# A change to a kernel

A Trainium2 kernel in raw Bass. Each change is traced through the code before it is run; then its result is given, and at the end why.

## The inputs

From the reference program:

~~~python
kernel_name = 'mk_macaron_d2_jaxref_r8_91cf25'
~~~

The reference program's inputs, by name, type and shape:

~~~text
L0_attn_x: float32 [2, 1024, 128]
L0_attn_Wq: float32 [128, 128]
L0_attn_bq: float32 [128]
L0_attn_Wk: float32 [128, 128]
L0_attn_bk: float32 [128]
L0_attn_Wv: float32 [128, 128]
L0_attn_bv: float32 [128]
L0_attn_Wo: float32 [128, 128]
L0_attn_bo: float32 [128]
L0_ffn_wi_w: float32 [512, 128]
L0_ffn_wo_w: float32 [128, 512]
L0_ffn_lora_As: float32 [8, 16, 128]
L0_ffn_lora_Bs: float32 [8, 512, 16]
L0_ffn_top_k_indices: int32 [2]
L0_ffn_top_k_values: float32 [2]
L1_attn_Wq: float32 [128, 128]
L1_attn_bq: float32 [128]
L1_attn_Wk: float32 [128, 128]
L1_attn_bk: float32 [128]
L1_attn_Wv: float32 [128, 128]
L1_attn_bv: float32 [128]
L1_attn_Wp: float32 [128, 128]
L1_attn_bp: float32 [128]
L1_ffn_weight: float32 [128, 128]
~~~

## The kernel

This version passes the check below. Parts that the changes do not touch are left out, as marked.

~~~python
import numpy as np
from contextlib import ExitStack, contextmanager
import concourse.bass as bass
from concourse import mybir
P = 128
BATCH, SEQ, HID = 2, 1024, 128
HEADS, HD = 16, 8
TILES = BATCH * SEQ // P
QT_TILES = SEQ // P
HB = BATCH * HEADS
FF, EXPERTS, RANK, TOPK = 512, 8, 16, 2
FC = FF // P
KEEP = int(SEQ * (1.0 - 0.9))
EPS = 1e-5
BIG = 2.0 ** 100
LOWEST = -3.0e38
CROWS = 9 * HD
ZROWS, YROWS = CROWS + 3, CROWS + 6
Z_START = 1.31
AIM1, AIM2 = 93, 91
DENSITY = 180.0
NSORT = 24
SEGS = 8
ISQ = float(1.0 / np.sqrt(np.float32(HD)))
C_ID, C_UP, C_HEAD, C_MASK = 0, 128, 256, 384
C_HSEL = C_MASK + 896
C_EXP = C_HSEL + HEADS
C_SEL0 = C_EXP + 1
C_SEL1 = C_SEL0 + 18
C_IOTA = C_SEL1 + 9
C_ROPE = C_IOTA + NSORT + 1
C_ALL = C_ROPE + 2 * SEQ
def shape_constants():
    c = np.zeros((P, C_ALL), np.float32)
    r = np.arange(P)
    c[:, C_ID:C_ID + P] = np.eye(P)
    c[:, C_UP:C_UP + P] = r[None, :] > r[:, None]
    c[:, C_HEAD:C_HEAD + P] = (r[:, None] // HD == r[None, :] // HD) / SEQ
    c[:, C_MASK:C_MASK + 896] = r[:, None] > np.arange(896)[None, :] - 384
    c[:, C_HSEL:C_HSEL + HEADS] = (r[:, None] // HD == np.arange(HEADS)[None, :]) / SEQ
    c[:, C_EXP] = r // RANK
    for d in range(HD + 1):
# ... lines 43 to 52 left out
    inv = (1.0 / np.float32(10000.0) ** (np.arange(half, dtype=np.float32) * np.float32(2.0) / np.float32(HD))).astype(np.float32)
    ang = np.arange(SEQ, dtype=np.float32)[:, None] * inv[None, :]
    freq = (r % HD) // 2
    c[:, C_ROPE:C_ROPE + SEQ] = np.cos(ang).T[freq]
    c[:, C_ROPE + SEQ:] = np.sin(ang).T[freq] * np.where(r % 2 == 0, -1.0, 1.0)[:, None]
    return c
def macaron_kernel(nc, consts, x_in, wq0, wk0, wv0, wo0, rows0, cols0, wi, wo_ff, lora_a, lora_b, idx, val,
                   wq1, wk1, wv1, wo1, rows1, cols1, wq1s, wk1s, wt, qs, ks, out):
    f32, bf, i32 = mybir.dt.float32, mybir.dt.bfloat16, mybir.dt.int32
    ALU, ACT, AX = mybir.AluOpType, mybir.ActivationFunctionType, mybir.AxisListType
    ctx = ExitStack()
    with ctx:
        def sb(name, shape, dt=f32):
            return ctx.enter_context(nc.sbuf_tensor(name, shape, dt))
        def sem(name):
            return ctx.enter_context(nc.semaphore(name))
        x = sb("x", [P, TILES, HID])
        ao = sb("ao", [P, TILES, HID])
        cst = sb("cst", [P, C_ALL])
        ident = cst[:, C_ID:C_ID + P]
# ... lines 73 to 75 left out
        maskb = sb("maskb", [P, 896], bf)
        ones = sb("ones", [P, P])
        w0 = sb("w0", [P, 3, P]); w1 = sb("w1", [P, 3, P])
        w1s = sb("w1s", [P, 2, P])
# ... lines 80 to 83 left out
        wi_sb = sb("wi_sb", [P, FF]); wo_sb = sb("wo_sb", [P, FC, P])
        idx_sb = sb("idx_sb", [P, TOPK], i32); idxf = sb("idxf", [P, TOPK]); esel = sb("esel", [P, TOPK])
        val_sb = sb("val_sb", [P, TOPK])
        wk_ff = sb("wk_ff", [P, TOPK, FF])
        wt_sb = sb("wt_sb", [P, P]); wtern = sb("wtern", [P, P]); wneg = sb("wneg", [P, P])
        wabs = sb("wabs", [P, 1]); wscale = sb("wscale", [P, 3])
        stat = sb("stat", [P, TILES, 6]); ln = sb("ln", [P, 6, TILES])
        eps = sb("eps", [P, 1])
        h = sb("h", [P, 2, 4, P]); hT = sb("hT", [P, 2, 4 * P])
        relu0 = sb("relu0", [P, 2, 4 * P]); relu1 = sb("relu1", [P, 2, 4 * P]); mix = sb("mix", [P, FC, 4 * P])
        qk_t = sb("qk_t", [P, 2, 4 * P]); res1 = sb("res1", [P, 2, 4 * P])
        rot = sb("rot", [P, 2, 4 * P])
        parts = sb("parts", [P, 2, 3, 4 * P], bf)
        qb = sb("qb", [P, TILES, HID], bf)
        qtok = sb("qtok", [P, TILES, HID], bf)
        kf = sb("kf", [P, 4, P])
        vf = sb("vf", [P, TILES, HID]); vres = sb("vres", [P, TILES, HID])
        vp = sb("vp", [P, 3, TILES, HID], bf)
        krow = sb("krow", [1, 2, P]); kcol = sb("kcol", [P, 1]); cov = sb("cov", [P, 144], bf)
        qc = sb("qc", [P, HID])
        mu = sb("mu", [P, TILES, HEADS]); sd = sb("sd", [P, TILES, HEADS]); par = sb("par", [P, 4, TILES, HEADS])
        QT = sb("QT", [P, 4, SEQ], bf); KT = sb("KT", [P, 4, SEQ], bf)
        pst = sb("pst", [P, 2, 4, QT_TILES])
        vg = sb("vg", [P, 2, QT_TILES, 32]); vu = sb("vu", [P, 2, QT_TILES, 32], bf)
        rmax = sb("rmax", [P, 2, QT_TILES]); cs = sb("cs", [P, 2, 2])
        t1 = sb("t1", [P, 2]); off2 = sb("off2", [P, 2]); cnt = sb("cnt", [P, QT_TILES])
        junk = sb("junk", [P, SEQ], bf); ind = sb("ind", [P, 2, SEQ], bf)
        cand = sb("cand", [P, QT_TILES, SEGS * 8]); cand2 = sb("cand2", [P, 2, SEGS * 8])
        srt = sb("srt", [P, QT_TILES, NSORT + 1])
        sel = sb("sel", [P, QT_TILES, NSORT + 1]); sm = sb("sm", [P, 12, QT_TILES])
        tm = sb("tm", [P, QT_TILES, 2]); tmr = sb("tmr", [P, 2, QT_TILES, 2])
        tmp = sb("tmp", [P, QT_TILES, 2, 3], bf); tmT = sb("tmT", [48, P], bf)
        em = sb("em", [P, 2, QT_TILES]); badc = sb("badc", [P, 1]); badi = sb("badi", [1, 1], i32)
        nb = sb("nb", [P, 2, 512], bf); G = sb("G", [P, 2, 512]); osb = sb("osb", [P, 512])
        fin = sb("fin", [P, 2, QT_TILES, 9]); frec = sb("frec", [P, QT_TILES])
        mark = sb("mark", [1, 2])
        fw = sb("fw", [P, SEQ]); fm = sb("fm", [P, 8])
        ps = ctx.enter_context(nc.psum_tensor("ps", [P, 8, 512], f32))
        const_in = sem("const_in")
        x_in_done = sem("x_in_done")
        out_done = sem("out_done")
        passed = sem("passed")
        dve_seq = sem("dve_seq")
        pool_seq = sem("pool_seq")
        prep_done = sem("prep_done")
        ffw_psum = sem("ffw_psum")
        ffw_done = sem("ffw_done")
        tern_psum = sem("tern_psum")
# ... lines 132 to 172 left out
        bad_ready = sem("bad_ready")
        bad_psum = sem("bad_psum")
        bad_int = sem("bad_int")
        fb_s = sem("fb_s")
        fb_read = sem("fb_read")
# ... lines 178 to 210 left out
        FB_READ_0 = 1
# ... lines 212 to 215 left out
        BAD_READY_0 = 1
        def settled(eng):
            eng.sem_inc(passed, 1)
        class Seq:
            def __init__(self, eng, counter):
                self.eng, self.s, self.n, self.k = eng, counter, 0, 0
            def link(self, ins, plain=False):
                self.n, self.k = self.n + 1, self.k + 1
                ins.then_inc(self.s, 1)
                self.eng.wait_ge(self.s, self.n)
                if plain:
                    settled(self.eng)
            @contextmanager
            def loop(self, count, per):
                start, k = self.n, self.k
                with self.eng.Fori(0, count) as i:
                    self.n = start + i * per
                    yield i
                assert self.k - k == per, (self.k - k, per)
                self.n, self.k = start + count * per, k + per * count
# ... lines 236 to 244 left out
        def cn(layer, hb, i):
            return base_n[layer] + hb * QT_TILES + i
        def cn2(layer, hb, c):
            return base_n2[layer] + hb * len(halves[layer]) + c
        def ch(layer, hb):
            return layer * HB + hb
        def over_heads(eng, layer, step):
            step(0, 0, None)
            with eng.Fori(0, (HB - 2) // 2) as i:
                step(i * 2 + 1, 1, i * 2)
                step(i * 2 + 2, 0, i * 2 + 1)
            step(HB - 1, 1, HB - 2)
            step(None, 0, HB - 1)
        def loaded(eng, layer, hb, p):
            if not (isinstance(hb, int) and hb < 0):
                eng.wait_ge((qk_loaded0, qk_loaded1)[p], 288 * (layer * HB // 2 + (hb - p) // 2 + 1))
        def bank(i):
            return ps[:, i, :]
        def SA(i):
            return ps[:, 2 * (i % 2):2 * (i % 2) + 2, :].rearrange("p a b -> p (a b)")
        ZB, LB, OB, XB = 4, 5, 6, 7
# ... lines 266 to 287 left out
                def load(hb, p):
                    slot = ch(layer, hb) % 4
                    for i in range(3):
                        for j in range(3):
                            for dst, scr, part in ((QT, qs, i), (KT, ks, j)):
                                r0 = HD * (3 * i + j)
                                sp.dma_start(dst[r0:r0 + HD, slot, :],
                                             scr[hb // HEADS, part, bass.ds((hb % HEADS) * HD, HD), :]
                                             ).then_inc((qk_loaded0, qk_loaded1)[p], 16)
                load(0, 0)
                def step(hA, p, hB):
                    if hA is None:
                        return
                    if not (isinstance(hA, int) and hA == HB - 1):
                        sp.wait_ge(l_ready, L_READY_0 + cn2(layer, hA - 2, 0))
                        loaded(sp, layer, hA - 1, 1 - p)
                        load(hA + 1, 1 - p)
                    sp.wait_ge(tm_copied, ch(layer, hA) + 1)
                    for t in range(QT_TILES):
                        sp.dma_start(QT[CROWS:YROWS, ch(layer, hA) % 4, t * P:(t + 1) * P],
                                     tmT[6 * t:6 * t + 6, :]).then_inc(tm_loaded, 16)
# ... lines 309 to 312 left out
        STAGES = [("ffn", 0, 0), ("qkv", 0, None), ("proj", 0, 1), ("ffn", 1, 2),
                  ("tern", 0, 3), ("qkv", 1, None), ("proj", 1, 4), ("tern", 1, 5)]
        LN_OF = {0: 0, 1: 1, 3: 2, 4: 3, 5: 4, 7: 5}
        X_BEFORE = {0: 0, 1: 1, 3: 2, 4: 3, 5: 4, 7: 5}
        def groups(eng, seq, per, body):
            if seq is None:
                with eng.Fori(0, 2) as b:
                    for half in range(2):
                        body(b, half)
            else:
                with seq.loop(2, per) as b:
                    for half in range(2):
                        body(b, half)
        def attention_of(s):
            return {1: 0, 5: 1}.get(s)
        @block.gpsimd
        def _(pool):
            for counter, start in (
# ... lines 331 to 333 left out
                    (s_free, S_FREE_0), (n_ready, N_READY_0), (exp_ready, EXP_READY_0), (pv_done, PV_DONE_0),
                    (fb_read, FB_READ_0), (o_copied, O_COPIED_0), (fin_psum, FIN_PSUM_0), (fin_done, FIN_DONE_0),
                    (tm_loaded, TM_LOADED_0), (bad_ready, BAD_READY_0),
            ):
                pool.sem_inc(counter, start)
            pool.wait_ge(prep_done, 1)
            for layer in range(2):
                if layer == 0:
                    pool.wait_ge(par_ready, 1)
                pool.wait_ge(v_ready, layer + 1)
                def step(hA, p, hB):
                    if hA is None:
                        return
                    b, hd = hA // HEADS, hA % HEADS
                    tl = bass.ds(b * QT_TILES, QT_TILES)
                    if layer == 0:
                        for k in range(4):
                            ins = nc.gpsimd.tensor_copy(pst[:, p, k, :].rearrange("p (t a) -> p t a", a=1),
                                                        par[:, k, tl, bass.ds(hd, 1)])
                        ins.then_inc(pst_ready, 1)
                    pool.wait_ge(pv_done, PV_DONE_0 + cn2(layer, hA - 1, 0))
                    nc.gpsimd.tensor_copy(vg[:, p, :, 0:HD], vf[:, tl, bass.ds(hd * HD, HD)]).then_inc(staged, 1)
                    if layer == 0:
                        for part in range(3):
                            nc.gpsimd.tensor_copy(vu[:, p, :, part * HD:(part + 1) * HD],
                                                  vp[:, part, tl, bass.ds(hd * HD, HD)]).then_inc(staged, 1)
                        for i in range(QT_TILES):
                            pool.wait_ge(c0_done, hA * QT_TILES + i + 1)
                            settled(pool)
                            nc.gpsimd.tensor_scalar(t1[:, i % 2:i % 2 + 1], cs[:, 0, i % 2:i % 2 + 1], pst[:, p, 1, i:i + 1],
                                                    pst[:, p, 2, i:i + 1], ALU.mult, ALU.add).then_inc(t1_ready, 1)
                            nc.gpsimd.tensor_scalar(off2[:, i % 2:i % 2 + 1], cs[:, 0, i % 2:i % 2 + 1], pst[:, p, 1, i:i + 1],
                                                    pst[:, p, 3, i:i + 1], ALU.mult, ALU.add).then_inc(pool_seq, 1)
                            pool.wait_ge(pool_seq, hA * QT_TILES + i + 1)
                            pool.wait_ge(c1_done, hA * QT_TILES + i + 1)
                            pool.wait_ge(bad_ready, BAD_READY_0 + hA)
                            settled(pool)
                            nc.gpsimd.tensor_scalar(srt[:, i, 0:1], cs[:, 1, i % 2:i % 2 + 1], pst[:, p, 1, i:i + 1],
                                                    off2[:, i % 2:i % 2 + 1], ALU.mult, ALU.add).then_inc(t2_ready, 1)
                over_heads(pool, layer, step)
        @block.scalar
        def _(act):
            def layer_norm(s):
                n = LN_OF[s]
                act.wait_ge(var_ready, n + 1)
                nc.scalar.activation(ln[:, 2, :], ln[:, 1, :], ACT.Sqrt, bias=eps[:]).then_inc(sd_ready, 1)
            def stage(s):
                kind, c, xo = STAGES[s]
                def body(b, half):
                    g = b * 2 + half
                    gg = 4 * s + g
                    act.wait_ge(hT_psum, gg + 1)
                    nc.scalar.activation(hT[:, half, :], bank(XB), ACT.Copy).then_inc(hT_ready, 1)
# ... lines 387 to 392 left out
                    if kind == "qkv":
                        kg = c * 4 + g
                        for t in range(4):
                            act.wait_ge(tok_psum, kg * 4 + t + 1)
                            tile = bass.ds(g * 4 + t, 1)
                            bk = bank(4 + t % 2)
                            if c == 0:
# ... lines 400 to 407 left out
                if kind == "qkv" and c == 0:
                    act.wait_ge(sd2_var, 1)
                    nc.scalar.activation(sd[:], sd[:], ACT.Sqrt).then_inc(sd2_ready, 1)
            def attention(layer):
                def exps(hB, cs_):
                    for c in cs_:
                        n2 = cn2(layer, hB, c)
                        act.wait_ge(l_ready, L_READY_0 + n2 + 1)
                        act.wait_ge(pv_done, PV_DONE_0 + n2 - 1)
                        nc.scalar.activation(G[:, c % 2, :], bank(LB), ACT.Exp).then_inc(exp_ready, 1)
                        if c == len0:
                            copy_o(hB, 0)
                def copy_o(hB, qb):
                    k = 2 * ch(layer, hB) + qb
                    act.wait_ge(pv_done, PV_DONE_0 + cn2(layer, hB, len(halves[layer]) if qb else len0))
                    act.wait_ge(fin_psum, FIN_PSUM_0 + k)
                    nc.scalar.activation(osb[:], bank(OB), ACT.Copy).then_inc(o_copied, 1)
                len0 = sum(1 for q, k in halves[layer] if q == 0)
                def step(hA, p, hB):
# ... lines 427 to 429 left out
                    if hB is not None and layer == 0:
                        act.wait_ge(mx_ready, hB + 1)
                        nc.scalar.activation(em[:, pB, :], sm[:, 6 + pB, :], ACT.Exp, scale=-1.0).then_inc(em_ready, 1)
                    for i in range(QT_TILES):
                        cs_ = sched[layer][i] if hB is not None else []
                        if layer == 0 and hA is not None:
                            n = hA * QT_TILES + i
                            act.wait_ge(rmax_done, n + 1)
                            nc.scalar.activation(junk[:], SA(i), ACT.Sign, bias=pst[:, p, 0, i:i + 1], scale=-1.0,
                                                 accum_out=cs[:, 0, i % 2:i % 2 + 1]).then_inc(c0_done, 1)
                        exps(hB, cs_[:1])
                        if layer == 0 and hA is not None:
                            act.wait_ge(t1_ready, n + 1)
                            act.wait_ge(c0_done, n + 1)
                            nc.scalar.activation(junk[:], SA(i), ACT.Sign, bias=t1[:, i % 2:i % 2 + 1], scale=-1.0,
                                                 accum_out=cs[:, 1, i % 2:i % 2 + 1]).then_inc(c1_done, 1)
                        exps(hB, cs_[1:])
                    if hA is not None:
                        act.wait_ge(tm_psum, ch(layer, hA) + 1)
                        act.wait_ge(tm_loaded, TM_LOADED_0 + 128 * ch(layer, hA))
                        nc.scalar.activation(tmT[:], bank(LB)[0:48, 0:64].bitcast(bf), ACT.Copy).then_inc(tm_copied, 1)
                    if hB is not None:
                        copy_o(hB, 1)
# ... lines 453 to 461 left out
        def _(pe):
            mm = nc.tensor.matmul
            def stage(s):
                kind, c, xo = STAGES[s]
                def body(b, half):
# ... lines 467 to 475 left out
                    if xo is not None:
                        yy = 4 * xo + g
                        Y = bank(4 + half)
                        pe.wait_ge(x_ready, X_READY_0 + yy - 1)
                    if kind == "ffn":
                        def down(fc):
                            pe.wait_ge(mix_ready, MIX_READY_0 + (c * 4 + g) * FC + fc + 1)
                            for t in range(4):
                                ins = mm(Y[:, t * P:(t + 1) * P], mix[:, fc, t * P:(t + 1) * P], wo_sb[:, fc, :],
                                         start=(fc == 0 and t == 0), stop=(fc == FC - 1), skip_group_check=True)
                            return ins
# ... lines 487 to 504 left out
                    if kind == "qkv":
# ... lines 506 to 513 left out
                        for t in range(4):
# ... lines 515 to 517 left out
                            mm(o, ones[0:1, :], brow[0:1, c, lo:3, :], start=True, stop=False)
                            mm(o, hT[:, half, t * P:(t + 1) * P], w[:, lo:3, :], start=False, stop=True).then_inc(tok_psum, 1)
                        if c == 0:
                            pe.wait_ge(kf_ready, 4 * (g + 1))
# ... lines 522 to 541 left out
            def attention(layer):
# ... lines 543 to 559 left out
                def final(hB, qb_):
                    k = 2 * ch(layer, hB) + qb_
                    pe.wait_ge(o_copied, O_COPIED_0 + k + 1)
                    if qb_ == 0:
                        pe.wait_ge(fin_done, FIN_DONE_0 + ch(layer, hB))
                    w = 18 if layer == 0 else 9
                    cc = C_SEL0 if layer == 0 else C_SEL1
                    for t in range(4):
                        q = qb_ * 4 + t
                        ins = mm(bank(XB)[:, q * 18:q * 18 + w], osb[:, t * P:(t + 1) * P], cst[:, cc:cc + w],
                                 start=True, stop=True)
                    ins.then_inc(fin_psum, 1)
                def half_step(hB, p, c, slot):
# ... lines 573 to 575 left out
                    if layer == 0:
# ... lines 577 to 581 left out
                        pe.wait_ge(n_ready, N_READY_0 + n2 + 1)
                        mm(bank(LB), negbig[:], nb[:, c % 2, :], start=False, stop=True).then_inc(l_ready, 1)
                    else:
                        pe.wait_ge(exp_ready, EXP_READY_0 + n2)
# ... lines 586 to 594 left out
                def push_down(hA, i):
                    pe.wait_ge(ind_ready, hA * QT_TILES + i + 1)
                    for b2 in range(2):
                        ins = mm(bank(2 * (i % 2) + b2), negbig[:], ind[:, i % 2, b2 * 512:(b2 + 1) * 512],
                                 start=False, stop=True, skip_group_check=True)
                    ins.then_inc(masked, 1)
                def step(hA, p, hB):
                    pB = 1 - p
                    if hA is not None:
                        slotA = ch(layer, hA) % 4
                        loaded(pe, layer, hA, p)
                    if hB is not None:
                        slotB = ch(layer, hB) % 4
                    for i in range(QT_TILES):
                        if hA is not None:
# ... lines 610 to 612 left out
                            pe.wait_ge(s_free, S_FREE_0 + n - 1)
                            width = SEQ if layer == 0 else (i + 1) * P
                            for b2 in range(2):
                                w = min(512, width - 512 * b2)
                                if w > 0:
                                    ins = mm(bank(2 * (i % 2) + b2)[:, 0:w], QT[0:CROWS, slotA, i * P:(i + 1) * P],
                                             KT[0:CROWS, slotA, b2 * 512:b2 * 512 + w], start=True, stop=True)
                            if layer == 1:
                                ins = mm(bank(2 * (i % 2) + i // 4)[:, (i % 4) * P:(i % 4 + 1) * P], negbig[:], upb[:],
                                         start=False, stop=True, skip_group_check=True)
                            ins.then_inc(s_ready, 1)
                        for c in (sched[layer][i] if hB is not None else []):
                            if c == 0:
                                pe.wait_ge(staged, 4 * (hB + 1) if layer == 0 else 4 * HB + hB + 1)
                                pe.wait_ge(tm_loaded, TM_LOADED_0 + 128 * (ch(layer, hB) + 1))
                            half_step(hB, pB, c, slotB)
                            if c == (10 if layer == 0 else 6):
                                final(hB, 0)
                    if hB is not None:
                        product(hB, pB, nh - 1)
                    if hA is not None:
                        if layer == 0:
                            push_down(hA, QT_TILES - 1)
                        if hB is not None:
                            pe.wait_ge(exp_ready, EXP_READY_0 + cn2(layer, hB, nh))
                        if layer == 0:
                            pe.wait_ge(bad_ready, BAD_READY_0 + hA + 1)
                            mm(bank(LB)[0:1, 0:1], badc[:], ones[:, 0:1], start=True, stop=True).then_inc(bad_psum, 1)
                            pe.wait_ge(bad_int, hA + 1)
                            settled(pe)
                            bad = pe.value_load(badi[0:1, 0:1], min_val=0, max_val=P * QT_TILES)
                            with pe.If(bad > 0):
                                with pe.Fori(0, QT_TILES) as t:
                                    pe.wait_ge(fb_read, FB_READ_0 + hA * QT_TILES + t)
                                    for b2 in range(2):
                                        ins = mm(bank(b2), QT[0:CROWS, slotA, bass.ds(t * P, P)],
                                                 KT[0:CROWS, slotA, b2 * 512:(b2 + 1) * 512], start=True, stop=True)
                                    ins.then_inc(fb_s, 1)
                            with pe.Else():
                                pe.sem_inc(fb_s, QT_TILES)
                        pe.wait_ge(tm_ready, ch(layer, hA) + 1)
                        settled(pe)
                        nc.tensor.transpose(bank(LB)[0:48, 0:64].bitcast(bf), tmp[:].rearrange("p t w r -> p (t w r)"),
                                            identb[:]).then_inc(tm_psum, 1)
                        pe.wait_ge(tm_copied, ch(layer, hA) + 1)
                    if hB is not None:
                        final(hB, 1)
                over_heads(pe, layer, step)
            pe.wait_ge(prep_done, 1)
            for k in range(TOPK):
                for fc in range(FC):
                    mm(bank(k)[:, fc * P:(fc + 1) * P], wi_sb[:, fc * P:(fc + 1) * P], ident, start=True, stop=False)
                    ins = mm(bank(k)[:, fc * P:(fc + 1) * P], la[:], lbs[:, k, fc * P:(fc + 1) * P], start=False, stop=True)
            ins.then_inc(ffw_psum, 1)
            mm(bank(2)[:, 0:1], ones[:], wabs[:], start=True, stop=True).then_inc(tern_psum, 1)
            pe.wait_ge(ffw_done, 2)
            for s in range(len(STAGES)):
# ... lines 670 to 673 left out
        def _(dve):
            V = nc.vector
            seq = Seq(dve, dve_seq)
            link = seq.link
            dve.wait_ge(const_in, 16 * 22)
            link(V.tensor_copy(identb[:], ident))
            link(V.tensor_scalar(negbig[:], ident, -BIG, None, ALU.mult))
            link(V.tensor_copy(upb[:], cst[:, C_UP:C_UP + P]))
            link(V.tensor_copy(maskb[:], cst[:, C_MASK:C_MASK + 896]))
            link(V.memset(ones[:], 1.0))
            link(V.memset(eps[:], EPS))
            link(V.memset(KT[:], 1.0))
            link(V.memset(QT[:], 0.0))
            link(V.memset(vg[:], 0.0))
            link(V.memset(vg[:, :, :, HD:HD + 1], 1.0))
# ... lines 689 to 708 left out
            LINKS = {("ffn", 0): 0, ("ffn", 1): 0, ("proj", 0): 0, ("proj", 1): 0, ("tern", 0): 0, ("tern", 1): 0,
                     ("qkv", 0): 35, ("qkv", 1): 26}
            def layer_norm(s):
# ... lines 712 to 722 left out
                link(V.tensor_scalar(ln[:, 1, :], ln[:, 1, :], 1.0 / HID, None, ALU.mult))
                V.scalar_tensor_tensor(ln[:, 1, :], ln[:, 3, :], 0.25, ln[:, 1, :], ALU.mult, ALU.add).then_inc(var_ready, 1)
                dve.wait_ge(sd_ready, n + 1)
                link(V.reciprocal(ln[:, 4, :], ln[:, 2, :]))
                link(V.scalar_tensor_tensor(ln[:, 5, :], ln[:, 0, :], -0.5, ln[:, 4, :], ALU.mult, ALU.mult))
            def stage(s):
                kind, c, xo = STAGES[s]
                def make_h(g, half):
                    gg = 4 * s + g
                    dve.wait_ge(hT_ready, HT_READY_0 + gg - 1)
                    for t in range(4):
                        tile = bass.ds(g * 4 + t, 1)
                        o = h[:, half, t, :].rearrange("p (a d) -> p a d", a=1)
                        if kind == "proj":
                            ins = V.tensor_copy(o, ao[:, tile, :])
                        else:
                            ins = V.tensor_scalar(o, x[:, tile, :], ln[:, 4, tile], ln[:, 5, tile], ALU.mult, ALU.add)
                    ins.then_inc(h_ready, 1)
                def split(w):
                    a = qk_t[:, w, :]
                    r = res1[:, w, :]
                    link(V.tensor_copy(parts[:, w, 0, :], a))
                    link(V.tensor_tensor(r, a, parts[:, w, 0, :], ALU.subtract))
                    link(V.tensor_copy(parts[:, w, 1, :], r))
                    link(V.tensor_tensor(r, r, parts[:, w, 1, :], ALU.subtract))
                    V.tensor_copy(parts[:, w, 2, :], r).then_inc(part_ready, 1)
                def body(b, half):
# ... lines 750 to 753 left out
                    if kind == "ffn":
                        for fc in range(FC):
# ... lines 756 to 762 left out
                            V.scalar_tensor_tensor(mix[:, fc, :], relu0[:, fc % 2, :], val_sb[:, 0:1], relu1[:, fc % 2, :],
                                                   ALU.mult, ALU.add).then_inc(mix_ready, 1)
                    if xo is not None:
                        dve.wait_ge(y_psum, Y_PSUM_0 + yy + 1)
                        xt = x[:, bass.ds(g * 4, 4), :]
                        V.scalar_tensor_tensor(xt, bank(4 + half).rearrange("p (a d) -> p a d", a=4),
                                               1.0 if kind == "proj" else 0.5, xt, ALU.mult, ALU.add).then_inc(x_ready, 1)
                    if kind == "qkv":
                        kg = c * 4 + g
                        dve.wait_ge(part_stored, PART_STORED_0 + 32 * kg)
                        for w in range(2):
                            dve.wait_ge(qk_psum, 2 * kg + w + 1)
                            if c == 0:
                                V.tensor_scalar(qk_t[:, w, :], bank(w), bcol[:, w:w + 1], ISQ if w == 0 else 1.0,
                                                ALU.add, ALU.mult).then_inc(qk_read, 1)
                                dve.wait_ge(qk_read, QK_READ_0 + 2 * kg + w + 1)
                            else:
                                cos = cst[:, C_ROPE + half * 512:C_ROPE + half * 512 + 512]
                                sin = cst[:, C_ROPE + SEQ + half * 512:C_ROPE + SEQ + half * 512 + 512]
                                link(V.scalar_tensor_tensor(qk_t[:, w, :], bank(w), bcol[:, 2 + w:3 + w], cos, ALU.add, ALU.mult))
                                V.scalar_tensor_tensor(rot[:, w, :], bank(2 + w), bcol[:, 4 + w:5 + w], sin, ALU.add,
                                                       ALU.mult).then_inc(qk_read, 1)
                                dve.wait_ge(qk_read, QK_READ_0 + 2 * kg + w + 1)
                                link(V.tensor_tensor(qk_t[:, w, :], qk_t[:, w, :], rot[:, w, :], ALU.add))
                                if w == 0:
                                    link(V.tensor_scalar(qk_t[:, w, :], qk_t[:, w, :], ISQ, None, ALU.mult))
                            split(w)
                            if c == 0 and w == 0:
                                V.tensor_copy(qb[:, bass.ds(g * 4, 4), :],
                                              parts[:, 0, 0, :].rearrange("p (a d) -> p a d", a=4)).then_inc(qb_ready, 1)
                        if c == 0 and half == 1:
                            dve.wait_ge(kf_used, KF_USED_0 + g + 1)
                            link(V.tensor_copy(krow[0:1, 0, :], bank(2)[0:1, 0:P]))
                            link(V.tensor_copy(kcol[:], bank(3)[:, 0:1]))
                            V.tensor_scalar(krow[0:1, 1, :], krow[0:1, 0, :], -1.0 / SEQ, None, ALU.mult).then_inc(cov_row, 1)
                            dve.wait_ge(cov_full, b + 1)
                            link(V.tensor_tensor(cov[:, 0:P], bank(6)[:, 0:P], cst[:, C_HEAD:C_HEAD + P], ALU.mult))
                            V.tensor_scalar(cov[:, P:P + HEADS], cst[:, C_HSEL:C_HSEL + HEADS], kcol[:], None,
                                            ALU.mult).then_inc(cov_ready, 1)
                            for t in range(QT_TILES):
                                j = b * QT_TILES + t
                                bk = bank(2 + t % 2)
                                tile = bass.ds(j, 1)
                                dve.wait_ge(stat_psum, j + 1)
                                link(V.tensor_tensor(qc[:].rearrange("p (a d) -> p a d", a=1),
                                                     bk[:, 0:P].rearrange("p (a d) -> p a d", a=1), qtok[:, tile, :], ALU.mult))
                                V.tensor_copy(mu[:, tile, :], bk[:, P:P + HEADS].rearrange("p (a d) -> p a d", a=1)).then_inc(stat_read, 1)
                                link(V.tensor_reduce(sd[:, tile, :].rearrange("p a d -> p (a d)"), qc[:].rearrange("p (h d) -> p h d", d=HD), AX.X, ALU.add))
                groups(dve, seq, LINKS[kind, c], body)
                if kind == "qkv":
                    dve.wait_ge(tok_read, TOK_READ_0 + 16 * (c + 1))
                    if c == 0:
                        V.tensor_scalar(sd[:], sd[:], 1e-12, None, ALU.max).then_inc(sd2_var, 1)
                        dve.wait_ge(stat_read, STAT_READ_0 + TILES)
                        dve.wait_ge(sd2_ready, 1)
                        link(V.scalar_tensor_tensor(par[:, 0], sd[:], Z_START, mu[:], ALU.mult, ALU.add))
                        link(V.tensor_scalar(par[:, 1], sd[:], -0.5 / DENSITY, None, ALU.mult))
                        link(V.scalar_tensor_tensor(par[:, 2], sd[:], (SEQ / 2 - AIM1) / DENSITY, par[:, 0], ALU.mult, ALU.add))
                        V.scalar_tensor_tensor(par[:, 3], sd[:], (SEQ / 2 - AIM2) / DENSITY, par[:, 2], ALU.mult,
                                               ALU.add).then_inc(par_ready, 1)
                        link(V.tensor_copy(vp[:, 0], vf[:]))
                        link(V.tensor_tensor(vres[:], vf[:], vp[:, 0], ALU.subtract))
                        link(V.tensor_copy(vp[:, 1], vres[:]))
                        link(V.tensor_tensor(vres[:], vres[:], vp[:, 1], ALU.subtract))
                        link(V.tensor_copy(vp[:, 2], vres[:]))
                    V.memset(mark[:], 0.0).then_inc(v_ready, 1)
            def attention(layer):
                before = seq.k
                def below(hB, c):
                    n2 = cn2(0, hB, c)
                    dve.wait_ge(z_ready, n2 + 1)
                    dve.wait_ge(pv_done, PV_DONE_0 + n2 - 1)
                    V.tensor_scalar(nb[:, c % 2, :], bank(ZB), 0.0, None, ALU.is_lt).then_inc(n_ready, 1)
                def sort(hA, i):
                    dve.wait_ge(masked, hA * QT_TILES + i + 1)
                    settled(dve)
                    for sg in range(SEGS):
                        w = SEQ // SEGS
                        ins = V.max(cand[:, i, sg * 8:sg * 8 + 8], SA(i)[:, sg * w:(sg + 1) * w])
                    ins.then_inc(s_free, 1)
                    dve.wait_ge(s_free, S_FREE_0 + hA * QT_TILES + i + 1)
                    settled(dve)
                    link(V.max(srt[:, i, 1:9], cand[:, i, :]), plain=True)
                    link(V.match_replace(cand2[:, 0, :], srt[:, i, 1:9], cand[:, i, :], LOWEST), plain=True)
                    link(V.max(srt[:, i, 9:17], cand2[:, 0, :]), plain=True)
                    link(V.match_replace(cand2[:, 1, :], srt[:, i, 9:17], cand2[:, 0, :], LOWEST), plain=True)
                    link(V.max(srt[:, i, 17:25], cand2[:, 1, :]))
                def select(hA, p):
                    iota = cst[:, C_IOTA:C_IOTA + NSORT + 1]
                    shape = [P, QT_TILES, NSORT + 1]
                    it = iota.rearrange("p (a n) -> p a n", a=1).to_broadcast(shape)
                    at, hi, lo, lm, ok, thr = (sm[:, j, :] for j in range(6))
                    link(V.tensor_scalar(at, cnt[:], -1.0, float(KEEP), ALU.mult, ALU.add))
                    for o in (hi, lo):
                        link(V.tensor_tensor(sel[:], it, at.rearrange("p (t a) -> p t a", a=1).to_broadcast(shape), ALU.is_equal))
                        link(V.tensor_tensor(sel[:], sel[:], srt[:], ALU.mult))
                        link(V.tensor_reduce(o, sel[:], AX.X, ALU.add))
                        if o is hi:
                            link(V.tensor_scalar(at, at, 1.0, None, ALU.add))
                    link(V.tensor_reduce(lm, cand[:].rearrange("p t (s e) -> p t s e", e=8)[:, :, :, 7], AX.X, ALU.max))
                    link(V.tensor_tensor(ok, lo, lm, ALU.is_ge))
                    link(V.scalar_tensor_tensor(ok, at, 1.0, ok, ALU.is_ge, ALU.mult))
                    link(V.scalar_tensor_tensor(ok, at, float(NSORT), ok, ALU.is_le, ALU.mult))
                    link(V.tensor_scalar(ok, ok, -1.0, 1.0, ALU.mult, ALU.add))
                    V.tensor_reduce(badc[:], ok, AX.X, ALU.add).then_inc(bad_ready, 1)
                    dve.wait_ge(bad_psum, hA + 1)
                    V.tensor_copy(badi[:], bank(LB)[0:1, 0:1]).then_inc(bad_int, 1)
                    dve.wait_ge(bad_int, hA + 1)
                    settled(dve)
                    bad = dve.value_load(badi[0:1, 0:1], min_val=0, max_val=P * QT_TILES)
                    rounds = KEEP // 8
                    start = seq.n
                    per = 2 + 2 * rounds + 2
                    with dve.If(bad > 0):
                        with seq.loop(QT_TILES, per) as t:
                            dve.wait_ge(fb_s, hA * QT_TILES + t + 1)
                            V.tensor_copy(fw[:], SA(0)).then_inc(fb_read, 1)
                            dve.wait_ge(fb_read, FB_READ_0 + hA * QT_TILES + t + 1)
                            link(V.memset(fm[:], 0.0), plain=True)
                            with seq.loop(rounds, 2):
                                link(V.max(fm[:], fw[:]), plain=True)
                                link(V.match_replace(fw[:], fm[:], fw[:], LOWEST), plain=True)
                            link(V.max(fm[:], fw[:]))
                            r = KEEP - 8 * rounds
                            link(V.tensor_copy(sm[:, 1, bass.ds(t, 1)], fm[:, r - 1:r]))
                            link(V.tensor_copy(sm[:, 2, bass.ds(t, 1)], fm[:, r:r + 1]))
                    with dve.Else():
                        dve.sem_inc(fb_read, QT_TILES)
                        dve.sem_inc(dve_seq, QT_TILES * per)
                    link(V.tensor_tensor(thr, hi, lo, ALU.add))
                    link(V.tensor_scalar(tm[:, :, 0], thr, -0.5, None, ALU.mult))
                    V.tensor_scalar(sm[:, 6 + p, :], rmax[:, p, :], 0.0, None, ALU.max).then_inc(mx_ready, 1)
                    dve.wait_ge(mx_ready, hA + 1)
                    link(V.scalar_tensor_tensor(tm[:, :, 1], thr, 0.5, sm[:, 6 + p, :], ALU.mult, ALU.subtract))
                def split_rows(hA):
                    link(V.tensor_copy(tmp[:, :, :, 0], tm[:]))
                    link(V.tensor_tensor(tmr[:, 0], tm[:], tmp[:, :, :, 0], ALU.subtract))
                    link(V.tensor_copy(tmp[:, :, :, 1], tmr[:, 0]))
                    link(V.tensor_tensor(tmr[:, 1], tmr[:, 0], tmp[:, :, :, 1], ALU.subtract))
                    ins = V.tensor_copy(tmp[:, :, :, 2], tmr[:, 1])
                    ins.then_inc(tm_ready, 1)
                def finish(hB, p):
# ... lines 905 to 907 left out
                    if layer == 0:
                        dve.wait_ge(em_ready, hB + 1)
                        link(V.tensor_tensor(fin[:, 0], fp[:, :, 9:18],
                                             em[:, p, :].rearrange("p (t a) -> p t a", a=1).to_broadcast([P, QT_TILES, 9]), ALU.mult))
                        ins = V.tensor_tensor(fin[:, 1], fp[:, :, 0:9], fin[:, 0], ALU.add)
                    else:
                        ins = V.tensor_copy(fin[:, 1], fp[:, :, 0:9])
                    ins.then_inc(fin_done, 1)
                    dve.wait_ge(fin_done, FIN_DONE_0 + n + 1)
                    link(V.reciprocal(frec[:], fin[:, 1, :, 8]))
                    b, hd = hB // HEADS, hB % HEADS
                    link(V.tensor_tensor(ao[:, bass.ds(b * QT_TILES, QT_TILES), bass.ds(hd * HD, HD)], fin[:, 1, :, 0:HD],
                                         frec[:].rearrange("p (t a) -> p t a", a=1).to_broadcast([P, QT_TILES, HD]), ALU.mult))
                def step(hA, p, hB):
                    for i in range(QT_TILES):
                        cs_ = sched[layer][i] if hB is not None and layer == 0 else []
                        if hA is not None:
                            n = cn(layer, hA, i)
                            dve.wait_ge(s_ready, n + 1)
                            width = SEQ if layer == 0 else (i + 1) * P
                            ins = V.tensor_reduce(rmax[:, p, i:i + 1], SA(i)[:, 0:width], AX.X, ALU.max)
                            ins.then_inc(rmax_done if layer == 0 else s_free, 1)
                        for c in cs_[:1]:
# ... lines 931 to 962 left out
def kernel(**inputs):
# ... lines 964 to 988 left out
    for name, v in host.items():
        v = np.ascontiguousarray(v)
        arrays["in_" + name] = v
        args[name] = nc.dram_tensor("in_" + name, v.shape, mybir.dt.from_np(v.dtype), kind="ExternalInput").ap()
    for name in ("qs", "ks"):
        args[name] = nc.dram_tensor(name, (BATCH, 3, HID, SEQ), mybir.dt.bfloat16, kind="Internal").ap()
    args["out"] = nc.dram_tensor("out_x", (BATCH * SEQ, HID), mybir.dt.float32, kind="ExternalOutput").ap()
# ... lines 996 to 999 left out
~~~

## The check

Each version is built for the chip and then run in the instruction-level simulator with its race detector on. The run must end, and the outputs must be finite and agree with the reference within bounds. A version can fail by a data race, a semaphore race, a deadlock, NaN or inf, wrong values, a read of memory that it has not written, or a refusal by the build. The simulator fills memory that was never written with NaN and refuses most reads of bytes that still belong to an earlier tile. The race detector takes semaphore waits and drains, with what follows from them, as order. Queue order serves between TensorE's matmuls and transposes, except in the row-tile case below; on another engine it does not order a compute instruction's write after an earlier compute instruction's read, whatever the distance. It also counts as data races, when nothing orders them, two engines on one PSUM bank and 32-partition quadrant, reads included; two matmuls from different row tiles of one tiling mode into one bank and quadrant; and two Pool instructions in which different Q7 cores both read or both write the same 16 partitions, the cores being counted from each operand's start partition. A wait on an engine's compute instruction covers its earlier compute instructions. Most reads of SBUF or PSUM bytes last written under another tensor's name are refused, padding included.

## Change 1, to the kernel above

~~~diff
--- before.py
+++ after.py
@@ -16,9 +16,9 @@
 LOWEST = -3.0e38
 CROWS = 9 * HD
 ZROWS, YROWS = CROWS + 3, CROWS + 6
-Z_START = 1.31
-AIM1, AIM2 = 93, 91
-DENSITY = 180.0
+Z_START = 1.29
+AIM1, AIM2 = 92.5, 90.5
+DENSITY1, DENSITY2 = 190.0, 225.0
 NSORT = 24
 SEGS = 8
 ISQ = float(1.0 / np.sqrt(np.float32(HD)))
@@ -101,9 +101,9 @@
         vp = sb("vp", [P, 3, TILES, HID], bf)
         krow = sb("krow", [1, 2, P]); kcol = sb("kcol", [P, 1]); cov = sb("cov", [P, 144], bf)
         qc = sb("qc", [P, HID])
-        mu = sb("mu", [P, TILES, HEADS]); sd = sb("sd", [P, TILES, HEADS]); par = sb("par", [P, 4, TILES, HEADS])
+        mu = sb("mu", [P, TILES, HEADS]); sd = sb("sd", [P, TILES, HEADS]); par = sb("par", [P, 5, TILES, HEADS])
         QT = sb("QT", [P, 4, SEQ], bf); KT = sb("KT", [P, 4, SEQ], bf)
-        pst = sb("pst", [P, 2, 4, QT_TILES])
+        pst = sb("pst", [P, 2, 5, QT_TILES])
         vg = sb("vg", [P, 2, QT_TILES, 32]); vu = sb("vu", [P, 2, QT_TILES, 32], bf)
         rmax = sb("rmax", [P, 2, QT_TILES]); cs = sb("cs", [P, 2, 2])
         t1 = sb("t1", [P, 2]); off2 = sb("off2", [P, 2]); cnt = sb("cnt", [P, QT_TILES])
@@ -113,7 +113,7 @@
         sel = sb("sel", [P, QT_TILES, NSORT + 1]); sm = sb("sm", [P, 12, QT_TILES])
         tm = sb("tm", [P, QT_TILES, 2]); tmr = sb("tmr", [P, 2, QT_TILES, 2])
         tmp = sb("tmp", [P, QT_TILES, 2, 3], bf); tmT = sb("tmT", [48, P], bf)
-        em = sb("em", [P, 2, QT_TILES]); badc = sb("badc", [P, 1]); badi = sb("badi", [1, 1], i32)
+        em = sb("em", [P, 2, QT_TILES]); badt = sb("badt", [P, QT_TILES + 1]); badi = sb("badi", [1, QT_TILES + 1], i32)
         nb = sb("nb", [P, 2, 512], bf); G = sb("G", [P, 2, 512]); osb = sb("osb", [P, 512])
         fin = sb("fin", [P, 2, QT_TILES, 9]); frec = sb("frec", [P, QT_TILES])
         mark = sb("mark", [1, 2])
@@ -347,7 +347,7 @@
                     b, hd = hA // HEADS, hA % HEADS
                     tl = bass.ds(b * QT_TILES, QT_TILES)
                     if layer == 0:
-                        for k in range(4):
+                        for k in range(5):
                             ins = nc.gpsimd.tensor_copy(pst[:, p, k, :].rearrange("p (t a) -> p t a", a=1),
                                                         par[:, k, tl, bass.ds(hd, 1)])
                         ins.then_inc(pst_ready, 1)
@@ -368,7 +368,7 @@
                             pool.wait_ge(c1_done, hA * QT_TILES + i + 1)
                             pool.wait_ge(bad_ready, BAD_READY_0 + hA)
                             settled(pool)
-                            nc.gpsimd.tensor_scalar(srt[:, i, 0:1], cs[:, 1, i % 2:i % 2 + 1], pst[:, p, 1, i:i + 1],
+                            nc.gpsimd.tensor_scalar(srt[:, i, 0:1], cs[:, 1, i % 2:i % 2 + 1], pst[:, p, 4, i:i + 1],
                                                     off2[:, i % 2:i % 2 + 1], ALU.mult, ALU.add).then_inc(t2_ready, 1)
                 over_heads(pool, layer, step)
         @block.scalar
@@ -637,17 +637,21 @@
                             pe.wait_ge(exp_ready, EXP_READY_0 + cn2(layer, hB, nh))
                         if layer == 0:
                             pe.wait_ge(bad_ready, BAD_READY_0 + hA + 1)
-                            mm(bank(LB)[0:1, 0:1], badc[:], ones[:, 0:1], start=True, stop=True).then_inc(bad_psum, 1)
+                            mm(bank(LB)[0:1, 0:QT_TILES + 1], ones[:, 0:1], badt[:], start=True, stop=True).then_inc(bad_psum, 1)
                             pe.wait_ge(bad_int, hA + 1)
                             settled(pe)
-                            bad = pe.value_load(badi[0:1, 0:1], min_val=0, max_val=P * QT_TILES)
+                            bad = pe.value_load(badi[0:1, QT_TILES:], min_val=0, max_val=P * QT_TILES)
                             with pe.If(bad > 0):
                                 with pe.Fori(0, QT_TILES) as t:
-                                    pe.wait_ge(fb_read, FB_READ_0 + hA * QT_TILES + t)
-                                    for b2 in range(2):
-                                        ins = mm(bank(b2), QT[0:CROWS, slotA, bass.ds(t * P, P)],
-                                                 KT[0:CROWS, slotA, b2 * 512:(b2 + 1) * 512], start=True, stop=True)
-                                    ins.then_inc(fb_s, 1)
+                                    bad_tile = pe.value_load(badi[0:1, bass.ds(t, 1)], min_val=0, max_val=P)
+                                    with pe.If(bad_tile > 0):
+                                        pe.wait_ge(fb_read, FB_READ_0 + hA * QT_TILES + t)
+                                        for b2 in range(2):
+                                            ins = mm(bank(b2), QT[0:CROWS, slotA, bass.ds(t * P, P)],
+                                                     KT[0:CROWS, slotA, b2 * 512:(b2 + 1) * 512], start=True, stop=True)
+                                        ins.then_inc(fb_s, 1)
+                                    with pe.Else():
+                                        pe.sem_inc(fb_s, 1)
                             with pe.Else():
                                 pe.sem_inc(fb_s, QT_TILES)
                         pe.wait_ge(tm_ready, ch(layer, hA) + 1)
@@ -816,9 +820,10 @@
                         dve.wait_ge(stat_read, STAT_READ_0 + TILES)
                         dve.wait_ge(sd2_ready, 1)
                         link(V.scalar_tensor_tensor(par[:, 0], sd[:], Z_START, mu[:], ALU.mult, ALU.add))
-                        link(V.tensor_scalar(par[:, 1], sd[:], -0.5 / DENSITY, None, ALU.mult))
-                        link(V.scalar_tensor_tensor(par[:, 2], sd[:], (SEQ / 2 - AIM1) / DENSITY, par[:, 0], ALU.mult, ALU.add))
-                        V.scalar_tensor_tensor(par[:, 3], sd[:], (SEQ / 2 - AIM2) / DENSITY, par[:, 2], ALU.mult,
+                        link(V.tensor_scalar(par[:, 1], sd[:], -0.5 / DENSITY1, None, ALU.mult))
+                        link(V.tensor_scalar(par[:, 4], sd[:], -0.5 / DENSITY2, None, ALU.mult))
+                        link(V.scalar_tensor_tensor(par[:, 2], sd[:], (SEQ / 2 - AIM1) / DENSITY1, par[:, 0], ALU.mult, ALU.add))
+                        V.scalar_tensor_tensor(par[:, 3], sd[:], (SEQ / 2 - AIM2) / DENSITY2, par[:, 2], ALU.mult,
                                                ALU.add).then_inc(par_ready, 1)
                         link(V.tensor_copy(vp[:, 0], vf[:]))
                         link(V.tensor_tensor(vres[:], vf[:], vp[:, 0], ALU.subtract))
@@ -863,29 +868,33 @@
                     link(V.tensor_tensor(ok, lo, lm, ALU.is_ge))
                     link(V.scalar_tensor_tensor(ok, at, 1.0, ok, ALU.is_ge, ALU.mult))
                     link(V.scalar_tensor_tensor(ok, at, float(NSORT), ok, ALU.is_le, ALU.mult))
-                    link(V.tensor_scalar(ok, ok, -1.0, 1.0, ALU.mult, ALU.add))
-                    V.tensor_reduce(badc[:], ok, AX.X, ALU.add).then_inc(bad_ready, 1)
+                    link(V.tensor_scalar(badt[:, 0:QT_TILES], ok, -1.0, 1.0, ALU.mult, ALU.add))
+                    V.tensor_reduce(badt[:, QT_TILES:], badt[:, 0:QT_TILES], AX.X, ALU.add).then_inc(bad_ready, 1)
                     dve.wait_ge(bad_psum, hA + 1)
-                    V.tensor_copy(badi[:], bank(LB)[0:1, 0:1]).then_inc(bad_int, 1)
+                    V.tensor_copy(badi[:], bank(LB)[0:1, 0:QT_TILES + 1]).then_inc(bad_int, 1)
                     dve.wait_ge(bad_int, hA + 1)
                     settled(dve)
-                    bad = dve.value_load(badi[0:1, 0:1], min_val=0, max_val=P * QT_TILES)
+                    bad = dve.value_load(badi[0:1, QT_TILES:], min_val=0, max_val=P * QT_TILES)
                     rounds = KEEP // 8
-                    start = seq.n
                     per = 2 + 2 * rounds + 2
                     with dve.If(bad > 0):
                         with seq.loop(QT_TILES, per) as t:
-                            dve.wait_ge(fb_s, hA * QT_TILES + t + 1)
-                            V.tensor_copy(fw[:], SA(0)).then_inc(fb_read, 1)
-                            dve.wait_ge(fb_read, FB_READ_0 + hA * QT_TILES + t + 1)
-                            link(V.memset(fm[:], 0.0), plain=True)
-                            with seq.loop(rounds, 2):
-                                link(V.max(fm[:], fw[:]), plain=True)
-                                link(V.match_replace(fw[:], fm[:], fw[:], LOWEST), plain=True)
-                            link(V.max(fm[:], fw[:]))
-                            r = KEEP - 8 * rounds
-                            link(V.tensor_copy(sm[:, 1, bass.ds(t, 1)], fm[:, r - 1:r]))
-                            link(V.tensor_copy(sm[:, 2, bass.ds(t, 1)], fm[:, r:r + 1]))
+                            bad_tile = dve.value_load(badi[0:1, bass.ds(t, 1)], min_val=0, max_val=P)
+                            with dve.If(bad_tile > 0):
+                                dve.wait_ge(fb_s, hA * QT_TILES + t + 1)
+                                V.tensor_copy(fw[:], SA(0)).then_inc(fb_read, 1)
+                                dve.wait_ge(fb_read, FB_READ_0 + hA * QT_TILES + t + 1)
+                                link(V.memset(fm[:], 0.0), plain=True)
+                                with seq.loop(rounds, 2):
+                                    link(V.max(fm[:], fw[:]), plain=True)
+                                    link(V.match_replace(fw[:], fm[:], fw[:], LOWEST), plain=True)
+                                link(V.max(fm[:], fw[:]))
+                                r = KEEP - 8 * rounds
+                                link(V.tensor_copy(sm[:, 1, bass.ds(t, 1)], fm[:, r - 1:r]))
+                                link(V.tensor_copy(sm[:, 2, bass.ds(t, 1)], fm[:, r:r + 1]))
+                            with dve.Else():
+                                dve.sem_inc(fb_read, 1)
+                                dve.sem_inc(dve_seq, per)
                     with dve.Else():
                         dve.sem_inc(fb_read, QT_TILES)
                         dve.sem_inc(dve_seq, QT_TILES * per)
~~~

### Trace

1. The diff, hunk by hunk.
- Constants: `Z_START`, `AIM1`, `AIM2` retuned; `DENSITY` splits into `DENSITY1`, `DENSITY2`.
- `par` and `pst` grow from 4 to 5 planes.
- `badc` [P,1] becomes `badt` [P,9]; `badi` becomes [1,9] i32.
- Pool copies 5 planes into `pst`; `pst_ready` sits on the last copy.
- Pool's `srt[:, i, 0:1]` takes `pst[:, p, 4, ...]` as slope.
- PE: the count matmul writes `bank(LB)[0:1, 0:9]`; the fallback gains a branch per tile, with `pe.sem_inc(fb_s, 1)` in the Else.
- DVE writes `par[:, 4]`, with one more `link`.
- DVE `select`: writes `badt`, copies 9 counts, branches per tile, with `dve.sem_inc(fb_read, 1)` and `dve.sem_inc(dve_seq, per)` in the Else.

2. Plane 4. `link(V.tensor_scalar(par[:, 4], ...))` is waited on by DVE before the instruction that carries `par_ready`, and Pool waits `par_ready >= 1`. The new `link` is outside `groups(...)`, so `LINKS` stays right. Pool writes `pst[:, p, 4, :]` in the fifth copy and reads it after `c1_done`, which follows ACT's wait `c0_done >= n+1`. The ACT lines that wait on `pst_ready` are left out. Source and destination both start at partition 0, so each Q7 core keeps its own partitions.

3. `badt` and the matmul. DVE writes columns 0..7 under `link`, then column 8 by `tensor_reduce`, which increments `bad_ready`. PE waits `BAD_READY_0 + hA + 1`. The matmul has lhsT `ones[:, 0:1]` [128,1] and rhs `badt` [128,9], giving [1,9] fp32, 36 bytes of bank 5, with `start=True`. The next head's write of `badt` follows DVE's wait on `bad_psum >= hA+1`, which covers PE's read. The copy to `badi` is [1,9] to [1,9]. Tile counts are at most 128 and the total at most 1024, matching `max_val`.

4. Totals. `KEEP = int(1024*0.0999..) = 102`, `rounds = 12`. The If branch links 1 + 24 + 1 + 2 = 28 = `per`, and the Else adds 28 to `dve_seq`. Each tile adds 1 to `fb_s` and 1 to `fb_read` in either branch, so each head adds 8 to each. Both engines read the same `badi` after `bad_int >= hA+1`, so they take the same branches. PE's matmul for a bad tile t needs `fb_read >= 1+8hA+t`, which DVE supplies after tiles below t. No cycle forms.

5. Is `fb_s` still met by one increment only? Take hA = 0, with tile 2 bad and the others clean.
- t=0,1: PE Else, `fb_s` = 2. DVE Else, `fb_read` = 1+2 = 3.
- t=2: PE passes `wait_ge(fb_read, 3)` and issues two matmuls into banks 0 and 1. The increment `ins.then_inc(fb_s, 1)` fires at completion.
- t=3: PE loads `badi[0, 3]` = 0 and runs `pe.sem_inc(fb_s, 1)`. This branch has no wait on `fb_read` or `fb_s`, and no drain.
The Trainium skill, page PSUM — Partial Sum Buffer, states that a sequencer-only instruction waits only for earlier instructions to be dispatched, so its increment can fire while a matmul is in flight. `fb_s` can reach 3 from the t=3 increment or from the matmul. DVE's `wait_ge(fb_s, 0+2+1)` can therefore be met by either one, and `V.tensor_copy(fw[:], SA(0))` can start before banks 0 and 1 are written.

6. What closed this before the change? Every trip began with `pe.wait_ge(fb_read, FB_READ_0 + hA*QT_TILES + t)`, and every increment in the loop rode on a matmul. The same page says that matmuls complete in program order. The only plain increment, `pe.sem_inc(fb_s, QT_TILES)`, came in a head with no fallback matmul. That wait has now moved inside the If, and the Else is left without it. In the opposite order, a clean tile followed by a bad one, the plain increment precedes the matmul's issue and is harmless. The exposed pattern is a bad tile t followed by a clean tile t+1, with t ≤ 6. At t=7 the loop ends, and the next `fb_s` increment comes after `bad_int` of the next head, which DVE issues after its copy.

7. Is the pattern reached? It needs a head with `bad > 0` and a clean tile after a bad one. This depends on data: 32 heads × 1024 rows pass through `ok`, which needs `at` in 1..24 and `lo >= lm`. The lines computing `cnt` are left out. With aim about 91, `KEEP` 102 and a window of 24, the margin is about 11 counts each side. The spread of a count near 100 after two secant steps is a few counts, over 32768 rows. `ok` also fails when one of 8 segments holds 8 or more of the roughly 12 needed values. For 12 values the chance per row is about 8 × 495 × (1/8)^8 × (7/8)^4 ≈ 1.4e-4, which gives several rows in 32768. Bad rows that sparse give a head with one or two bad tiles, and seven times in eight the tile is not the last. The pattern is very likely reached.

8. The DVE side. For a bad tile, `dve.wait_ge(fb_read, ...+t+1)` follows the copy, and the last `link` waits for all earlier DVE work. The next trip's `dve.sem_inc(fb_read, 1)` and `sem_inc(dve_seq, per)` therefore come after completion. For a clean tile, the work in front was waited on through `bad_int`. PE's wait on `fb_read` for a later bad tile still implies that the previous copy out of banks 0 and 1 is complete.

9. `value_load` of `badi[0:1, ds(t,1)]` in the loop. Both loads follow the wait on `bad_int` and `settled`. DVE overwrites `badi` only after `bad_psum >= hA+2`, which PE issues after its loop. DVE's own loads precede that write in its stream, with link waits between. The offsets 0..7 and 8 are in bounds and 4-byte aligned. Whether nested If with more registers builds is something the Trainium skill does not say.

10. Values. Clean tiles keep `hi` and `lo` from the fast path, where `ok` = 1 in every row. The constants only move the search thresholds, and a miss falls to the exact path. SBUF growth is 1 KiB for `par` and about 130 bytes for the rest.

11. Weighing. Steps 2 to 4 and 8 to 10 close. Step 5 leaves an unordered pair of increments on `fb_s` that can both meet DVE's wait. The bank 0/1 race between the matmul and the copy follows from that wait, so it ranks second. The fault needs a sparse bad tile, which step 7 finds likely. The forecast is a semaphore race on `fb_s` at the first head with a bad tile followed by a clean one. A data race report on the same spot is the next candidate, and a pass is possible only if the pattern never occurs.

Verdict before the run: it fails with a semaphore race (chance of passing: 17 in 100).

### Result

The version failed with a semaphore race.

~~~text
SemaphoreRace: DVE (I-8128) waits for semaphore $154 fb_s >= 12, which can be met by PE (I-4025) (incremented it to 9), PE (I-4025) (incremented it to 10), PE (I-4025) (incremented it to 11), PE (I-4023) (incremented it to 12) and also by PE (I-4025) (incremented it to 9), PE (I-4025) (incremented it to 10), PE (I-4025) (incremented it to 11), PE (I-4025) (incremented it to 13), PE (I-4025) (incremented it to 14), PE (I-4025) (incremented it to 15), PE (I-4025) (incremented it to 16): on hardware the wait may pass after either.
~~~

## Trying a fix

Step 5 found it. Here hA is 1 and t is 3: `fb_s` >= 12 is 8 + 3 + 1. I-4023, the matmul, makes 12; I-4025, the Else increment, makes 9 to 11 and 13 to 16. As step 6 says, the wait on `fb_read` must again precede both branches.

~~~diff
--- before.py
+++ after.py
@@ -644,7 +644,8 @@
                             with pe.If(bad > 0):
                                 with pe.Fori(0, QT_TILES) as t:
+                                    pe.wait_ge(fb_read, FB_READ_0 + hA * QT_TILES + t)
+                                    settled(pe)
                                     bad_tile = pe.value_load(badi[0:1, bass.ds(t, 1)], min_val=0, max_val=P)
                                     with pe.If(bad_tile > 0):
-                                        pe.wait_ge(fb_read, FB_READ_0 + hA * QT_TILES + t)
                                         for b2 in range(2):
                                             ins = mm(bank(b2), QT[0:CROWS, slotA, bass.ds(t * P, P)],
~~~

Before the increment of tile 4, PE now needs `fb_read` >= 13, which DVE supplies only after its wait for 12 and its copy. Every later `fb_s` increment is therefore ordered after that wait. DVE reaches each count from earlier tiles alone, so no deadlock forms, and the totals stay 8 per head. Remaining risks are the extra plain increment of `passed`, and a second fault in the nested branches or in the retuned thresholds that this one hid. Chance of passing: 85 in 100.

The patched version passed the check.

The run confirms the cause and the patch, though the patched version was not run on a chip. The patch cures the fault and gives up PE running ahead over clean tiles. "must again precede both branches" is too strong, and step 6 says only that the Else was left without the wait: a wait in the Else for `fb_s >= hA * QT_TILES + t` would also order its increment. `settled(pe)` was not tested alone.

## Why change 1 failed

The rule comes from the Trainium skill, page PSUM — Partial Sum Buffer: a sequencer-only increment waits only for earlier instructions to be dispatched, not completed. On a chip, `V.tensor_copy(fw[:], SA(0))` could then read unfinished scores and collide with the matmul in the bank, so the harm is real. The earlier kernel waited on `fb_read` on every trip and incremented inside the loop only on matmuls.

The trace in hindsight. Step 5 decided it, and step 6 named the moved `fb_read` wait and the pattern of a bad tile followed by a clean one. Both hold.

The runs settle two doubts: the nested If builds (step 9), and the pattern is reached (step 7). Step 7 rested on a guess, with an assumed 12 values per row and the `cnt` lines left out. Step 2 rested on the left-out `pst_ready` waits. The second fault named, the copy racing the matmul on banks 0 and 1, is absent from the patched version, because the moved wait closes it too.

To carry over. When a loop gains a branch that skips work with a plain `sem_inc` on a counter that the other branch raises by `then_inc`, run a working trip followed by a skipping trip. Check that a wait or a drain ahead of the plain increment implies completion of the earlier instruction.
